# A change to a kernel

A Trainium2 kernel in Tile for eight cores. Each change is traced through the code before it is run; then its result is given, and at the end why.

## The reference

~~~python
import numpy as np
import jax
import jax.numpy as jnp
def _softmax(x, axis=-1):
    return jax.nn.softmax(x, axis=axis)
def _gelu(x):
    return jax.nn.gelu(x, approximate=True)
def _silu(x):
    return jax.nn.silu(x)
def _sigmoid(x):
    return jax.nn.sigmoid(x)
def _layernorm(x, axis=-1, eps=1e-05):
    m = jnp.mean(x, axis=axis, keepdims=True)
    v = jnp.var(x, axis=axis, keepdims=True)
    return (x - m) / jnp.sqrt(v + eps)
def _scatter_add(tgt, idx, src, axis=0):
    return tgt.at[idx].add(src)
def _segment_sum(src, seg, n):
    return jax.ops.segment_sum(src, seg, n)
kernel_name = 'mk_conv_preact_d2_conv_nhwc384_r4_81de7d'
def setup_float32(seed: int=0):
    np.random.seed(seed)
    _w = jnp.asarray
    def _rec_inputs():
        import jax
        import jax.numpy as jnp
        _gk = jax.random.key(0)
        x = -0.0001476 + 0.9999 * jax.random.normal(jax.random.fold_in(_gk, 1), (32, 56, 56, 96), jnp.float32)
        return x
    x = _rec_inputs()
    def _L0_conv_setup():
        import jax, jax.numpy as jnp
        import numpy as np
        B, H, W, C = (32, 56, 56, 96)
        HEADS, K, PAD, STRIDE = (12, 3, 1, 2)
        KK = K * K
        key = jax.random.key(0)
        ks = jax.random.split(key, 5)
        x = jax.random.normal(ks[0], (B, H, W, C), jnp.float32)
        W_v = jax.random.normal(ks[1], (C, C), jnp.float32) / np.float32(np.sqrt(C))
        W_a = jax.random.normal(ks[2], (C, KK * KK * HEADS), jnp.float32) / np.float32(np.sqrt(C))
        b_a = jnp.zeros((KK * KK * HEADS,), jnp.float32)
        W_o = jax.random.normal(ks[3], (C, C), jnp.float32) / np.float32(np.sqrt(C))
        b_o = jnp.zeros((C,), jnp.float32)
        return {'x': x, 'W_v': W_v, 'W_a': W_a, 'b_a': b_a, 'W_o': W_o, 'b_o': b_o}
    _L0_conv_all = _L0_conv_setup()
    _L0_conv_in = {k: v for k, v in _L0_conv_all.items() if k in ('W_v', 'W_a', 'b_a', 'W_o', 'b_o')}
    del _L0_conv_all
    def _L1_conv_setup():
        import jax, jax.numpy as jnp
        import numpy as np
        from jax import lax
        key = jax.random.key(0)
        k1, k2 = jax.random.split(key)
        x = jax.random.normal(k1, (16, 28, 28, 96), dtype=jnp.float32)
        w = jax.random.normal(k2, (3, 3, 96, 1), dtype=jnp.float32)
        return {'x': x, 'w': w}
    _L1_conv_all = _L1_conv_setup()
    _L1_conv_in = {k: v for k, v in _L1_conv_all.items() if k in ('w',)}
    del _L1_conv_all
    return {'x': x, 'L0_conv_W_v': _L0_conv_in['W_v'], 'L0_conv_W_a': _L0_conv_in['W_a'], 'L0_conv_b_a': _L0_conv_in['b_a'], 'L0_conv_W_o': _L0_conv_in['W_o'], 'L0_conv_b_o': _L0_conv_in['b_o'], 'L1_conv_w': _L1_conv_in['w']}
def reference_float32(x, L0_conv_W_v, L0_conv_W_a, L0_conv_b_a, L0_conv_W_o, L0_conv_b_o, L1_conv_w):
    import jax
    import jax.numpy as jnp
    def _L0_conv_ref(x, W_v, W_a, b_a, W_o, b_o):
        import jax, jax.numpy as jnp
        import numpy as np
        B, H, W, C = (32, 56, 56, 96)
        HEADS, K, PAD, STRIDE = (12, 3, 1, 2)
        KK = K * K
        b, hh, ww, c = x.shape
        hd = c // HEADS
        h, w = (-(-hh // STRIDE), -(-ww // STRIDE))
        scale = hd ** (-0.5)
        ii = (jnp.arange(h) * STRIDE)[:, None] + jnp.arange(K)
        jj = (jnp.arange(w) * STRIDE)[:, None] + jnp.arange(K)
        v = x @ W_v
        v_pad = jnp.pad(v, ((0, 0), (PAD, PAD), (PAD, PAD), (0, 0)))
        v_patch = v_pad[:, ii[:, :, None, None], jj[None, None, :, :], :]
        v_un = v_patch.transpose(0, 1, 3, 2, 4, 5).reshape(b, h * w, KK, HEADS, hd).transpose(0, 3, 1, 2, 4)
        x_pool = x.reshape(b, h, STRIDE, w, STRIDE, c).mean(axis=(2, 4))
        a = x_pool @ W_a + b_a
        a = a.reshape(b, h * w, HEADS, KK, KK).transpose(0, 2, 1, 3, 4)
        a = jax.nn.softmax(a * scale, axis=-1)
        out = jnp.einsum('bnpqk,bnpkd->bnpqd', a, v_un)
        out = out.transpose(0, 2, 3, 1, 4).reshape(b, h, w, K, K, c).transpose(0, 1, 3, 2, 4, 5)
        folded = jnp.zeros((b, hh + 2 * PAD, ww + 2 * PAD, c), x.dtype)
        folded = folded.at[:, ii[:, :, None, None], jj[None, None, :, :], :].add(out)
        y = folded[:, PAD:PAD + hh, PAD:PAD + ww, :]
        return y @ W_o + b_o
    def _L1_conv_ref(x, w):
        import jax, jax.numpy as jnp
        import numpy as np
        from jax import lax
        kh, kw, C, mult = w.shape
        w_clip = jnp.clip(w, -1.0, 1.0)
        binary_kernel = w_clip + lax.stop_gradient(jnp.sign(w_clip) - w_clip)
        k = binary_kernel.reshape(kh, kw, 1, C * mult)
        out = lax.conv_general_dilated(x, k, window_strides=(1, 1), padding='SAME', rhs_dilation=(1, 1), dimension_numbers=('NHWC', 'HWIO', 'NHWC'), feature_group_count=C)
        return out
    def _gn(v, G=32, eps=1e-05):
        B_, H_, W_, C_ = v.shape
        g = v.reshape(B_, H_, W_, G, C_ // G)
        m = jnp.mean(g, axis=(1, 2, 4), keepdims=True)
        s = jnp.var(g, axis=(1, 2, 4), keepdims=True)
        return ((g - m) / jnp.sqrt(s + eps)).reshape(v.shape)
    def _ln_c(v, eps=1e-06):
        m = jnp.mean(v, axis=-1, keepdims=True)
        s = jnp.var(v, axis=-1, keepdims=True)
        return (v - m) / jnp.sqrt(s + eps)
    def _ln_t(v, eps=1e-05):
        m = jnp.mean(v, axis=-1, keepdims=True)
        s = jnp.var(v, axis=-1, keepdims=True)
        return (v - m) / jnp.sqrt(s + eps)
    def _to_tokens(v):
        B_, H_, W_, C_ = v.shape
        return v.reshape(B_, H_ * W_, C_)
    def _from_tokens(t, like):
        return t.reshape(like.shape)
    x = x + _L0_conv_ref(_gn(x), L0_conv_W_v, L0_conv_W_a, L0_conv_b_a, L0_conv_W_o, L0_conv_b_o)
    x = x + _L1_conv_ref(_gn(x), L1_conv_w)
    return x
_drawn_inputs = setup_float32
def setup_float32(seed=0):
    import zlib
    import numpy as np
    out = dict(_drawn_inputs(seed))
    spreads = {'L0_conv_b_a': (0.0, 0.58), 'L0_conv_b_o': (0.0, 0.1)}
    factors = {}
    for name, (base, spread) in spreads.items():
        noise = np.random.default_rng([zlib.crc32(name.encode()), seed]).standard_normal(out[name].shape)
        drawn = base * np.exp(spread * noise) if base else spread * noise
        out[name] = jnp.asarray(drawn.astype(out[name].dtype))
    for name, factor in factors.items():
        out[name] = (out[name] * factor).astype(out[name].dtype)
    return out
def setup_inputs():
    return {k: jnp.asarray(v).astype(jnp.bfloat16) for k, v in setup_float32(0).items()}
def reference(**inputs):
    out = reference_float32(**{k: v.astype(jnp.float32) for k, v in inputs.items()})
    return jax.tree.map(lambda v: v.astype(jnp.bfloat16), out)
~~~

## The kernel

This version passes the check below.

~~~python
import numpy as np
from concourse import bass, mybir
from concourse.libnrt import (
    PhysicalAddress,
    get_dma_mask_from_physical,
    logical_to_physical_core_id,
)
BF = mybir.dt.bfloat16
F32 = mybir.dt.float32
AF = mybir.ActivationFunctionType
ALU = mybir.AluOpType
NIMG = 4
TLW = 9 * 512 + 16
NE = 492
def input_shard_spec():
    return {"x": (("core_a", "core_b", "hbm"), None, None, None)}
def V(ap, off, dims, p0=None, p1=None):
    a = ap[:] if p0 is None else ap[p0:p1]
    return bass.AP(a.tensor, a.offset + off, [a.ap[0]] + [list(d) for d in dims])
def _bf(a):
    import ml_dtypes
    return np.asarray(a, dtype=ml_dtypes.bfloat16)
NPR = 3
def kernel(tc, ins, outs):
    nc = tc.nc
    x, out = ins["x"], outs[0]
    w_v, w_a, b_a = ins["L0_conv_W_v"], ins["L0_conv_W_a"], ins["L0_conv_b_a"]
    w_o, b_o, w_c = ins["L0_conv_W_o"], ins["L0_conv_b_o"], ins["L1_conv_w"]
    rbuf = [
        nc.dram_tensor(f"rbuf{n}", [7, 56, 56, 96], BF) for n in range(NIMG)
    ]
    with (
        tc.sbuf_pool(name="const", bufs=1) as cp,
        tc.sbuf_pool(name="work", bufs=1) as wp,
        tc.psum_pool(name="ps", bufs=1) as pp,
        tc.collective(
            replica_groups=[list(range(8))],
            shared_outs=[rb[:] for rb in rbuf],
            sems=9,
        ) as tcc,
    ):
        nc.scalar.preload_act_table_set("natural_log_exp_and_others")
        ones = cp.tile([128, 192], BF, name="ones")
        nc.gpsimd.memset(ones[:], 1.0)
        mhalf = cp.tile([96, 1], F32, name="mhalf")
        nc.gpsimd.memset(mhalf[:], -0.5)
        X = [cp.tile([128, 14 * 192 + 32], BF, name=f"X{n}") for n in range(NIMG)]
        nc.vector.memset(X[0][:, 0:1360], 0.0)
        nc.gpsimd.memset(X[0][:, 1360:], 0.0)
        nc.vector.memset(X[1][:], 0.0)
        nc.vector.memset(X[2][:], 0.0)
        nc.gpsimd.memset(X[3][:], 0.0)
        def load(n, ib, q):
            q.dma_start(
                out=V(X[n], 0, [[192, 14], [1, 192]], 32 * ib, 32 * ib + 28),
                in_=x[n, 14 * ib : 14 * ib + 14, :, :].rearrange(
                    "r (j two) c -> j r (two c)", two=2
                ),
            )
        load(0, 0, nc.sync)
        load(0, 1, nc.scalar)
        load(0, 2, nc.sync)
        load(0, 3, nc.scalar)
        eye = np.eye(128, dtype=np.float32)
        mj = (np.arange(128) % 32 < 27).astype(np.float32)
        mi = (np.arange(128) < 96).astype(np.float32)
        big = 1.0e18
        pm = np.zeros((128, 96), np.float32)
        for h in range(12):
            for d in range(8):
                pm[h * 8 + d, d * 12 + h] = 1.0
        cpk = np.concatenate(
            [eye, np.concatenate([eye[:64, :64]] * 2, 0),
             np.diag(big * (1.0 - mj)), np.diag(big * (1.0 - mi)), pm], 1)
        CW = cpk.shape[1]
        cpk_d = nc.inline_tensor(_bf(cpk), name="cpk_d")
        cpkt = cp.tile([128, CW], BF, name="cpkt")
        nc.sync.dma_start(out=cpkt[:], in_=cpk_d[:, :])
        ident = cpkt[:, 0:128]
        i2 = cpkt[:, 128:192]
        bigj = cpkt[:, 192:320]
        bigi = cpkt[:, 320:448]
        pmt = cpkt[0:96, 448:544]
        grp = np.kron(np.eye(32), np.ones((3, 3))).astype(np.float32) / (56 * 56 * 3.0)
        fpk_d = nc.inline_tensor(
            np.concatenate([eye[:96, :96], grp], 1).astype(np.float32), name="fpk_d"
        )
        fpk = cp.tile([96, 192], F32, name="fpk")
        nc.scalar.dma_start(out=fpk[:], in_=fpk_d[:, :])
        identf = fpk[:, 0:96]
        grpm = fpk[:, 96:192]
        wa_st = cp.tile([97, 972], BF, name="wa_st")
        nc.sync.dma_start(out=wa_st[0:96, :], in_=w_a[:, :])
        nc.scalar.dma_start(out=wa_st[96:97, :], in_=b_a[:].unsqueeze(0))
        wv_st = cp.tile([96, 96], BF, name="wv_st")
        nc.scalar.dma_start(out=wv_st[:], in_=w_v[:, :])
        wo_st = cp.tile([96, 96], BF, name="wo_st")
        nc.sync.dma_start(out=wo_st[:], in_=w_o[:, :])
        bo_st = cp.tile([96, 1], BF, name="bo_st")
        nc.scalar.dma_start(out=bo_st[:], in_=b_o[:].unsqueeze(1))
        wc_st = cp.tile([96, 9], BF, name="wc_st")
        nc.scalar.dma_start(
            out=wc_st[:], in_=w_c.rearrange("kh kw c o -> c (kh kw o)")
        )
        for n in range(1, NIMG):
            for ib in range(4):
                load(n, ib, nc.sync)
        wa = cp.tile([97, 2 * NE], BF, name="wa")
        def wcp(dst, cnt, src):
            dims = [c for c in cnt]
            so, ss = src
            sz = 1
            ds = []
            for c in reversed(dims):
                ds.insert(0, [sz, c])
                sz *= c
            nc.scalar.activation(
                V(wa, dst, ds), V(wa_st, so, [[s, c] for s, c in zip(ss, dims)]),
                AF.Identity,
            )
        for qi, q in enumerate((4, 5, 7, 8)):
            wcp(qi * 108, (3, 3, 12), (q * 9, (1, 3, 81)))
        wcp(432, (2, 2, 12), (4, (1, 3, 81)))
        wcp(480, (12,), (8, (81,)))
        B0 = NE
        for qi, q in enumerate((3, 6)):
            wcp(B0 + qi * 72, (2, 3, 12), (q * 9 + 1, (1, 3, 81)))
        wcp(B0 + 144, (2, 3, 12), (27, (27, 3, 81)))
        wcp(B0 + 216, (2, 3, 12), (9, (9, 1, 81)))
        for qi, q in enumerate((1, 2)):
            wcp(B0 + 288 + qi * 72, (3, 2, 12), (q * 9 + 3, (1, 3, 81)))
        wcp(B0 + 432, (3, 12), (0, (1, 81)))
        wcp(B0 + 468, (2, 12), (3, (3, 81)))
        wv = cp.tile([96, 96], BF, name="wv")
        nc.scalar.activation(
            V(wv, 0, [[12, 8], [1, 12]]), V(wv_st, 0, [[1, 8], [8, 12]]), AF.Identity
        )
        def pair(name, shape, dt=BF, n=2, p=96):
            return [cp.tile([p] + shape, dt, name=f"{name}{k}") for k in range(n)]
        S = 17 * 96
        xn = pair("xn", [TLW])
        x1 = pair("x1", [TLW], p=128)
        xn2 = pair("xn2", [TLW], p=128, n=1)
        xp = pair("xp", [8 * 128 + 16], p=97)
        VT = pair("VT", [5 * S], p=128)
        PRs = pair("PR", [64 * 96], p=128, n=NPR)
        yb = pair("yb", [2 * 384 + 32], p=128)
        zer_d = nc.inline_tensor(_bf(np.zeros((1, 2 * S))), name="zer_d")
        def edges(t, eng):
            eng.memset(V(t, 0, [[1, 512]], 0, t.shape[0]), 0.0)
            eng.memset(V(t, 8 * 512, [[1, 528]], 0, t.shape[0]), 0.0)
            eng.memset(V(t, 512, [[32, 112], [30, 2], [1, 2]], 0, t.shape[0]), 0.0)
        bo = cp.tile([96, 1], F32, name="bo")
        wo = cp.tile([96, 96], BF, name="wo")
        wcs = cp.tile([96, 9], F32, name="wcs")
        wcn = cp.tile([96, 9], F32, name="wcn")
        diag = cp.tile([128, 10, 64], BF, name="diag")
        dfull = cp.tile([96, 10, 96], BF, name="dfull")
        def early_setup():
            edges(xn[0], nc.vector)
            for k in range(2):
                nc.gpsimd.memset(xp[k][96:97, :], 4.0)
                nc.gpsimd.memset(xp[k][0:96, 1024:], 0.0)
                nc.gpsimd.dma_start(
                    out=V(VT[k], 0, [[1, S]], 0, 1), in_=zer_d[:, 0:S]
                )
                nc.gpsimd.dma_start(
                    out=V(VT[k], 3 * S, [[1, 2 * S]], 127, 128), in_=zer_d[:, :]
                )
            edges(xn[1], nc.vector)
        def late_setup():
            for t in yb:
                nc.gpsimd.memset(t[:, 768:], 0.0)
            nc.gpsimd.tensor_scalar(wcs[:], wc_st[:], 0.0, None, op0=ALU.is_gt)
            nc.gpsimd.tensor_scalar(wcn[:], wc_st[:], 0.0, None, op0=ALU.is_lt)
            nc.gpsimd.tensor_tensor(wcs[:], wcs[:], wcn[:], op=ALU.subtract)
            nc.gpsimd.memset(diag[96:128, :, :], 0.0)
            for t in range(9):
                nc.gpsimd.tensor_scalar(
                    dfull[:, t, :], ident[0:96, 0:96], wcs[:, t : t + 1], None,
                    op0=ALU.mult,
                )
            nc.gpsimd.tensor_copy(out=dfull[:, 9, :], in_=ident[0:96, 0:96])
            nc.gpsimd.tensor_copy(out=diag[0:64, :, :], in_=dfull[0:64, :, 0:64])
            nc.gpsimd.memset(diag[64:96, :, 32:64], 0.0)
            nc.gpsimd.tensor_copy(out=diag[64:96, :, 0:32], in_=dfull[64:96, :, 64:96])
            for t in x1 + xn2:
                nc.gpsimd.memset(t[96:128, :], 0.0)
                edges(t, nc.gpsimd)
        def wsetup():
            nc.scalar.activation(bo[:], bo_st[:], AF.Identity)
            ps = pp.tile([96, 96], F32, name="wo_ps", tag="one", bufs=6)
            nc.tensor.matmul(ps[:], pmt, wo_st[:], start=True, stop=True)
            nc.scalar.activation(wo[:], ps[:], AF.Identity)
        gst = {}
        def gs1(key, st):
            ps = pp.tile([96, 2], F32, name="gs_ps", tag="one", bufs=6)
            nc.tensor.matmul(ps[:], grpm, st[:], start=True, stop=True)
            gst[key] = ps
        def gs2(key):
            ps = gst[key]
            m = wp.tile([96, 2], F32, name="gs_m", tag="gs_m", bufs=2)
            nc.vector.tensor_copy(out=m[:], in_=ps[:])
            v = wp.tile([96, 1], F32, name="gs_v", tag="gs_v", bufs=2)
            nc.vector.scalar_tensor_tensor(
                out=v[:], in0=m[:, 0:1], scalar=m[:, 0:1], in1=m[:, 1:2],
                op0=ALU.mult, op1=ALU.subtract,
            )
            nc.vector.tensor_scalar(v[:], v[:], -1.0, 1e-5, op0=ALU.mult, op1=ALU.add)
            s = cp.tile([96, 1], F32, name=f"gs_s{key}")
            nc.gpsimd.tensor_tensor(s[:], v[:], mhalf[:], op=ALU.pow)
            t = cp.tile([96, 1], F32, name=f"gs_t{key}")
            nc.vector.scalar_tensor_tensor(
                out=t[:], in0=m[:, 0:1], scalar=-1.0, in1=s[:],
                op0=ALU.mult, op1=ALU.mult,
            )
            gst[key] = (s, t)
        def interior(t, i0=0, ni=7):
            return V(t, (i0 + 1) * 512 + 2, [[32, 16 * ni], [1, 28]], 0, 96)
        def halos(t, lo=True, hi=True):
            if hi:
                nc.vector.tensor_copy(
                    out=V(t, 8 * 512, [[128, 4], [1, 96]], 0, 96),
                    in_=V(t, 512 + 32, [[128, 4], [1, 96]], 0, 96),
                )
            if lo:
                nc.vector.tensor_copy(
                    out=V(t, 256 + 32, [[128, 2], [1, 96]], 0, 96),
                    in_=V(t, 7 * 512 + 256, [[128, 2], [1, 96]], 0, 96),
                )
        grams = {}
        def gram(n):
            Xn = X[n]
            gr = pp.tile([128, 98], F32, name="gram", tag="one", bufs=6)
            for k in range(28):
                blk = Xn[:, k * 96 : k * 96 + 128]
                nc.tensor.matmul(
                    gr[:, 0:96], blk, Xn[:, k * 96 : k * 96 + 96],
                    start=(k == 0), stop=(k == 27), skip_group_check=True,
                )
                nc.tensor.matmul(
                    gr[:, 96:98], blk, ones[:, 0:2],
                    start=False, stop=(k == 27), skip_group_check=True,
                )
            grams[n] = gr
        def gstat(n):
            gr = grams[n]
            st = wp.tile([96, 2], F32, name="st", tag="st", bufs=4)
            junk = wp.tile([96, 96], F32, name="junk", tag="junkg", bufs=2)
            nc.vector.tensor_copy(out=st[:, 0:1], in_=gr[0:96, 96:97])
            nc.vector.scalar_tensor_tensor(
                out=junk[:], in0=gr[0:96, 0:96], scalar=1.0, in1=identf,
                op0=ALU.mult, op1=ALU.mult, accum_out=st[:, 1:2],
            )
            grams[n] = st
        def tposes(n, h):
            ni = 2 if h < 3 else 1
            ps = pp.tile([96, 1024], BF, name="xT_ps", tag="one", bufs=6)
            for u in range(4 * ni):
                k = 8 * h + u
                nc.tensor.transpose(
                    ps[:, u * 128 : u * 128 + 128], X[n][:, k * 96 : k * 96 + 96], ident
                )
            return ps
        def xevac(n, h, ps, dve=False):
            ni = 2 if h < 3 else 1
            s, t = gst[f"a{n}"]
            if dve:
                nc.vector.tensor_scalar(
                    interior(xn[n % 2], 2 * h, ni),
                    V(ps, 0, [[32, 16 * ni], [1, 28]], 0, 96),
                    s[:], t[:], op0=ALU.mult, op1=ALU.add,
                )
                return
            nc.scalar.activation(
                interior(xn[n % 2], 2 * h, ni),
                V(ps, 0, [[32, 16 * ni], [1, 28]]),
                AF.Identity, bias=t[:], scale=s[:],
            )
        def pooled(n, i0=0, i1=8):
            b = n % 2
            m = i1 - i0
            tmp = wp.tile([96, 8, 256], BF, name="ptmp", tag="ptmp", bufs=1)
            o = 512 * (1 + i0)
            nc.vector.tensor_tensor(
                tmp[:, i0:i1, :],
                V(xn[b], o, [[512, m], [1, 256]]),
                V(xn[b], o + 256, [[512, m], [1, 256]]),
                op=ALU.add,
            )
            nc.vector.tensor_tensor(
                V(xp[b], 128 * i0, [[128, m], [1, 128]], 0, 96),
                tmp[:, i0:i1, 0:128],
                tmp[:, i0:i1, 128:256],
                op=ALU.add,
            )
        def values(n, c):
            b = n % 2
            R0 = 5 * c
            nr = min(5, 17 - R0)
            for co in range(2):
                ps = pp.tile([128, 512], F32, name="v_ps", tag="one", bufs=6)
                for r in range(nr):
                    rr = R0 + r - 1
                    off = (rr // 2 + 1) * 512 + (2 * (rr % 2) + co) * 128 + 2
                    nc.tensor.matmul(
                        ps[:, r * 96 : r * 96 + 96],
                        xn[b][:, off : off + 128],
                        wv[:],
                        start=True, stop=True,
                    )
                nc.scalar.activation(
                    V(VT[b], (1 + co) * S + R0 * 96, [[1, nr * 96]]),
                    ps[:, 0 : nr * 96],
                    AF.Identity,
                )
        def shifts(n, R0=0, R1=17):
            b = n % 2
            w = (R1 - R0) * 96
            o = R0 * 96
            for p0, p1 in ((0, 112), (112, 127)):
                nc.sync.dma_start(
                    out=V(VT[b], 3 * S + o, [[S, 2], [1, w]], p0, p1),
                    in_=V(VT[b], S + o, [[S, 2], [1, w]], p0 + 1, p1 + 1),
                )
                nc.sync.dma_start(
                    out=V(VT[b], o, [[1, w]], p0 + 1, p1 + 1),
                    in_=V(VT[b], 2 * S + o, [[1, w]], p0, p1),
                )
        BT = ((0, 4), (4, 3))
        Es = {}
        TS = 2 * NE
        def logits(n, ii):
            b = n % 2
            bt = 0 if ii < 4 else 1
            i0, T = BT[bt]
            if ii == i0:
                Es[n, bt] = wp.tile([128, T, TS], BF, name=f"E{bt}", tag=f"E{bt}", bufs=2)
            e = Es[n, bt]
            def S_(di, dj):
                o = (ii + di) * 128 + 2 + dj
                return xp[b][:, o : o + 128]
            banks = (
                ((0, 432, S_(0, 0)), (432, 60, S_(1, 1))),
                ((432, 60, S_(1, 1)), (0, 216, S_(0, 1)), (216, 216, S_(1, 0))),
            )
            for bk, segs in enumerate(banks):
                ps = pp.tile([128, 512], F32, name="l_ps", tag="one", bufs=6)
                for o, w, lhs in segs:
                    nc.tensor.matmul(
                        ps[:, o : o + w], lhs, wa[:, bk * NE + o : bk * NE + o + w],
                        start=True, stop=True, skip_group_check=True,
                    )
                nc.scalar.activation(
                    e[:, ii - i0, bk * NE : bk * NE + NE], ps[:, 0:NE], AF.Exp,
                    scale=float(0.25 * 8.0 ** -0.5),
                )
        rs = {}
        def denoms(n, bt, t0=0, T=None):
            e = Es[n, bt]
            T = BT[bt][1] if T is None else T
            eo = t0 * TS
            dn = pp.tile([128, 512], F32, name="den", tag="one", bufs=6)
            o1, o3, o2, o0 = 0, 48 * T, 72 * T, 96 * T
            regs = (
                (o1, 4, 108, [k * 12 for k in range(9)], None),
                (o3, 2, 72, [NE + 288 + k * 12 for k in range(6)],
                 (36, [NE + 216 + k * 12 for k in range(3)])),
                (o2, 2, 72, [NE + k * 12 for k in range(6)],
                 (36, [NE + 144 + k * 12 for k in range(3)])),
                (o0, 1, 0, [432 + k * 12 for k in range(4)]
                 + [NE + 432 + k * 12 for k in range(5)], None),
            )
            for ro_, nq, qs, offs, extra in regs:
                lst = [(o, qs) for o in offs]
                if extra:
                    lst += [(o, extra[0]) for o in extra[1]]
                for k, (o, q_) in enumerate(lst):
                    nc.tensor.matmul(
                        dn[:, ro_ : ro_ + T * nq * 12].rearrange(
                            "p (t q h) -> p t q h", t=T, q=nq
                        ),
                        ident,
                        V(e, eo + o, [[TS, T], [q_, nq], [1, 12]]),
                        start=(k == 0 and ro_ == 0), stop=(k == len(lst) - 1),
                        skip_group_check=True,
                    )
            W = 108 * T
            masks = [(o2, 36 * T, bigj)]
            if bt == 1:
                masks += [(o3 + 24 * (T - 1), 24, bigi), (o0 + 12 * (T - 1), 12, bigi)]
            for mo, mw, mt in masks:
                nc.tensor.matmul(
                    dn[:, mo : mo + mw], mt, ones[:, 0:mw],
                    start=False, stop=True, skip_group_check=True,
                )
            lf = wp.tile([128, 432], F32, name="lf", tag="lf", bufs=2)
            r = wp.tile([128, 432], BF, name="r", tag="r", bufs=2)
            nc.scalar.activation(lf[:, 0:W], dn[:, 0:W], AF.Ln)
            nc.scalar.activation(r[:, 0:W], lf[:, 0:W], AF.Exp, scale=-1.0)
            rs[n, bt, t0] = r
        def normalise(n, bt, t0=0, T=None):
            e, r = Es[n, bt], rs[n, bt, t0]
            T = BT[bt][1] if T is None else T
            eo = t0 * TS
            o1, o3, o2, o0 = 0, 48 * T, 72 * T, 96 * T
            def norm(o, nq, nk, ro_):
                ap = V(e, eo + o, [[TS, T], [1, nq * nk * 12]])
                nc.vector.tensor_tensor(
                    ap, ap, V(r, ro_, [[12, T * nq], [0, nk], [1, 12]]), op=ALU.mult
                )
            norm(0, 4, 9, o1)
            norm(432, 1, 4, o0)
            norm(NE, 2, 6, o2)
            norm(NE + 144, 2, 3, o2)
            norm(NE + 216, 2, 3, o3)
            norm(NE + 288, 2, 6, o3)
            norm(NE + 432, 1, 5, o0)
            def addto(od, dd, os_, ds):
                a = V(e, eo + od, dd)
                nc.vector.tensor_tensor(a, a, V(e, eo + os_, ds), op=ALU.add)
            addto(108 + 72, [[TS, T], [216, 2], [1, 36]],
                  NE + 144, [[TS, T], [36, 2], [1, 36]])
            addto(216 + 24, [[TS, T], [36, 6], [1, 12]],
                  NE + 216, [[TS, T], [12, 6], [1, 12]])
            addto(324 + 96, [[TS, T], [1, 12]], NE + 432, [[TS, T], [1, 12]])
            addto(NE + 72 + 24, [[TS, T], [36, 2], [1, 12]],
                  NE + 444, [[TS, T], [12, 2], [1, 12]])
            addto(NE + 288 + 72 + 48, [[TS, T], [1, 24]],
                  NE + 468, [[TS, T], [1, 24]])
        sms, yTs = {}, {}
        def products(n, ii):
            VTb = VT[n % 2]
            bt = 0 if ii < 4 else 1
            e, eo = Es[n, bt], (ii - BT[bt][0]) * TS
            PR = PRs[(7 * n + ii) % NPR]
            r0 = 2 * ii * 96
            def prod(po, nq, ncc, nr, cs0, rofs, eofs):
                w = nq * ncc * nr
                nc.vector.tensor_tensor(
                    V(PR, po, [[1, w * 96]]),
                    V(VTb, cs0 * S + r0 + rofs * 96,
                      ([[0, nq]] if nq > 1 else []) + [[S, ncc], [1, nr * 96]]),
                    V(e, eo + eofs, [[12, w], [0, 8], [1, 12]]),
                    op=ALU.mult,
                )
            prod(0, 4, 3, 3, 0, 0, 0)
            prod(3456, 2, 2, 3, 3, 0, NE)
            prod(3456 + 1152, 2, 3, 2, 0, 3, NE + 288)
            prod(3456 + 2304, 1, 2, 2, 3, 3, 432)
        P1 = [(k * 96, 864, 4, 0, 1) for k in range(9)]
        P2 = [(3456 + k * 96, 576, 2, 1, 2) for k in range(6)]
        P3 = [(4608 + k * 96, 576, 2, 2, 1) for k in range(6)]
        P4 = [(5760 + k * 96, 96, 1, 3, 1) for k in range(4)]
        HALF = (P1[:5] + P2[:3] + P3[:2] + P4[:2], P1[5:] + P2[3:] + P3[2:] + P4[2:])
        def ysum(n, ii):
            PR = PRs[(7 * n + ii) % NPR]
            ps = pp.tile([128, 2, 512], F32, name="y_ps", tag="y", bufs=1)
            for k in range(max(len(h) for h in HALF)):
                for c in range(2):
                    if k >= len(HALF[c]):
                        continue
                    o, qs, nq, c0, cs = HALF[c][k]
                    for r in range(2):
                        nc.tensor.matmul(
                            V(ps, r * 512 + c0 * 96, [[cs * 96, nq], [1, 96]],
                              64 * c, 64 * c + 64),
                            i2[64 * r : 64 * r + 64, :],
                            V(PR, o, [[qs, nq], [1, 96]], 64 * r, 64 * r + 64),
                            start=(k == 0), stop=(k == len(HALF[c]) - 1),
                            tile_position=(64 * r, 64 * c),
                            skip_group_check=True,
                        )
            nc.scalar.activation(
                yb[ii % 2][:, 0:768].rearrange("p (r f) -> p r f", r=2),
                ps[:, :, 0:384],
                AF.Identity,
            )
        def yflip(n, ii):
            y = yb[ii % 2]
            ps = pp.tile([128, 512], F32, name="yf_ps", tag="one", bufs=6)
            for cls in range(4):
                for r in range(2):
                    o = r * 384 + cls * 96
                    nc.tensor.matmul(
                        ps[:, cls * 128 + 64 * r : cls * 128 + 64 * r + 64],
                        y[:, o : o + 128],
                        i2,
                        start=True, stop=True, skip_group_check=True,
                    )
            yT = wp.tile([96, 512], BF, name="yT", tag="yT", bufs=2)
            nc.scalar.activation(yT[:], ps[0:96, :], AF.Identity)
            yTs[n, ii] = yT
        def project(n, ii):
            b = n % 2
            if ii == 0:
                sms[n] = wp.tile([96, 2, 7], F32, name="x1s", tag="x1s", bufs=2)
            sums = sms[n]
            yT = yTs[n, ii]
            px = pp.tile([96, 512], F32, name="px", tag="one", bufs=6)
            nc.tensor.matmul(
                px[:], wo[:], yT[:], start=True, stop=False, skip_group_check=True
            )
            for c in range(4):
                k = 4 * ii + c
                nc.tensor.matmul(
                    px[:, c * 128 : c * 128 + 128],
                    X[n][:, k * 96 : k * 96 + 96],
                    ident,
                    start=False, stop=True, skip_group_check=True,
                )
            src = V(px, 0, [[32, 16], [1, 28]])
            nc.scalar.activation(
                interior(x1[b], ii, 1), src, AF.Identity,
                bias=bo[:], accum_out=sums[:, 0, ii : ii + 1],
            )
            junk = wp.tile([96, 448], BF, name="junk2", tag="junk2", bufs=2)
            nc.scalar.activation(
                junk[:].rearrange("p (a j) -> p a j", j=28), src, AF.Square,
                bias=bo[:], accum_out=sums[:, 1, ii : ii + 1],
            )
        def cstats(n):
            st = wp.tile([96, 2], F32, name="st2", tag="st", bufs=4)
            nc.vector.tensor_reduce(
                out=st[:], in_=sms[n][:], axis=mybir.AxisListType.X, op=ALU.add
            )
            gs1(f"c{n}", st)
        def cnorm(n):
            b = n % 2
            gs2(f"c{n}")
            s, t = gst[f"c{n}"]
            nc.vector.tensor_scalar(
                interior(xn2[0]), interior(x1[b]), s[:], t[:], op0=ALU.mult, op1=ALU.add
            )
            halos(xn2[0])
        obs = {}
        def taps(n, ii, cls):
            ro, co = cls // 2, cls % 2
            for tap in range(9):
                r_, c_ = ro + tap // 3 - 1, co + tap % 3 - 1
                yield xn2[0], (
                    (ii + 1 + r_ // 2) * 512
                    + (2 * (r_ % 2) + c_ % 2) * 128
                    + 2 + c_ // 2
                )
            yield x1[n % 2], (ii + 1) * 512 + cls * 128 + 2
        def convw(n, ii):
            if ii == 0:
                obs[n] = wp.tile([128, 7 * 384], BF, name="ob", tag="ob", bufs=2)
            ps = pp.tile([128, 512], F32, name="cw_ps", tag="one", bufs=6)
            for cls in range(4):
                for tap, (src, o) in enumerate(taps(n, ii, cls)):
                    nc.tensor.matmul(
                        ps[:, cls * 96 : cls * 96 + 96],
                        src[0:96, o : o + 128],
                        dfull[:, tap, :],
                        start=(tap == 0), stop=(tap == 9), skip_group_check=True,
                    )
            nc.scalar.activation(
                obs[n][:, ii * 384 : ii * 384 + 384], ps[:, 0:384], AF.Identity
            )
        def conv(n, ii, ev=None):
            b = n % 2
            if ii == 0:
                obs[n] = wp.tile([128, 7 * 384], BF, name="ob", tag="ob", bufs=2)
            ob = obs[n]
            ps = [
                pp.tile([128, 512], F32, name="c_ps", tag="one", bufs=6) for _ in range(2)
            ]
            for cls in range(4):
                ro, co = cls // 2, cls % 2
                for tap in range(10):
                    if tap < 9:
                        r_, c_ = ro + tap // 3 - 1, co + tap % 3 - 1
                        o = (
                            (ii + 1 + r_ // 2) * 512
                            + (2 * (r_ % 2) + c_ % 2) * 128
                            + 2 + c_ // 2
                        )
                        src = xn2[0]
                    else:
                        o = (ii + 1) * 512 + cls * 128 + 2
                        src = x1[b]
                    for g in range(2):
                        w = 64 - 32 * g
                        nc.tensor.matmul(
                            ps[g][:, cls * w : cls * w + w],
                            src[64 * g : 64 * g + 64, o : o + 128],
                            diag[64 * g : 64 * g + 64, tap, 0:w],
                            start=(tap == 0), stop=(tap == 9),
                            tile_position=(64 * g, 0),
                            skip_group_check=True,
                        )
            for g in range(2):
                w = 64 - 32 * g
                dst = V(ob, ii * 384 + 64 * g, [[96, 4], [1, w]])
                src = V(ps[g], 0, [[w, 4], [1, w]])
                if ev is not None and g == 0:
                    nc.vector.tensor_copy(out=dst, in_=src)
                else:
                    nc.scalar.activation(dst, src, AF.Identity)
        IMG = 56 * 56 * 96
        ROW = 56 * 96
        def pieces(n, ob, rbase, r0, nr):
            for ib in range(4):
                a = 14 * ib + r0
                yield (
                    rbase[a : a + nr, :, :].rearrange("r (j two) c -> j r (two c)", two=2),
                    V(ob, r0 * 192, [[192, nr], [1, 192]], 32 * ib, 32 * ib + 28),
                )
        def send(n, sem, r0=0, nr=14):
            ob = obs[n]
            for arm in tc.SwitchCoreId([mybir.EngineType.Pool, mybir.EngineType.SP], n=256):
                rank = arm.logical % 8
                dst = logical_to_physical_core_id(
                    arm.logical - rank, arm.node_id_4 & 1, trn_type="TRN2"
                )
                if rank == 0:
                    if n == 0:
                        tcc.wait_entry_barrier(synchronizes=[rbuf[0][:]])
                    for d, s_ in pieces(n, ob, out[n], r0, nr):
                        nc.sync.dma_start(out=d, in_=s_)
                else:
                    pa = PhysicalAddress.from_phys(dst)
                    mask = get_dma_mask_from_physical(arm.pa.phys, dst)
                    for d, s_ in pieces(n, ob, rbuf[n][rank - 1], r0, nr):
                        tcc.remote_dma(
                            d, s_, remote_sem=tcc.sems[sem], pid=pa.pnc,
                            routing_id=pa.rid, dma_engine_mask=mask,
                        )
        def recv(n, sem, r0=0, nr=14):
            for arm in tc.SwitchCoreId([mybir.EngineType.Pool, mybir.EngineType.SP], n=256):
                rank = arm.logical % 8
                me = arm.pa.phys
                if rank:
                    continue
                total = 0
                for r in range(1, 8):
                    src = logical_to_physical_core_id(
                        arm.logical + r, arm.node_id_4 & 1, trn_type="TRN2"
                    )
                    total += 4 * bin(get_dma_mask_from_physical(src, me)).count("1")
                tcc.wait_inc(tcc.sems[sem], total, acquire=[rbuf[n][:]])
                oo, rr = out[n + 4], rbuf[n][0]
                w = IMG // 16 if nr == 14 else nr * ROW // 16
                for ib in range(1 if nr == 14 else 4):
                    a = (14 * ib + r0) * ROW
                    nc.sync.dma_start(
                        out=bass.AP(oo.tensor, oo.offset + a, [[w, 16], [4 * IMG, 7], [1, w]]),
                        in_=bass.AP(rr.tensor, rr.offset + a, [[w, 16], [IMG, 7], [1, w]]),
                    )
        ENG = {mybir.EngineType.PE, mybir.EngineType.Activation, mybir.EngineType.DVE}
        def lead():
            early_setup()
            gram(0)
            gstat(0)
            gs1("a0", grams[0])
            gs2("a0")
            for h in range(4):
                xevac(0, h, tposes(0, h), dve=(h % 2 == 1))
                if h == 0:
                    halos(xn[0], lo=False)
                if h == 1:
                    pooled(0, 0, 3)
            halos(xn[0], hi=False)
            pooled(0, 3, 8)
            logits(0, 0)
            logits(0, 1)
            values(0, 0)
            values(0, 1)
            shifts(0, 0, 10)
            denoms(0, 0, 0, 2)
            logits(0, 2)
            logits(0, 3)
            values(0, 2)
            values(0, 3)
            shifts(0, 10, 17)
            denoms(0, 0, 2, 2)
            late_setup()
            wsetup()
            normalise(0, 0, 0, 2)
            gram(1)
        def prep(m, step):
            if step == 0:
                for h in range(4):
                    xevac(m, h, tposes(m, h), dve=(h % 2 == 1))
            if step == 1:
                halos(xn[m % 2])
                pooled(m)
                for c in range(4):
                    values(m, c)
                shifts(m)
                logits(m, 0)
            if step == 2:
                for j in (1, 2, 3):
                    logits(m, j)
            if step == 3:
                denoms(m, 0)
                logits(m, 4)
            if step == 4:
                logits(m, 5)
                logits(m, 6)
            if step == 5:
                normalise(m, 0)
                denoms(m, 1)
        def slot(n, ii):
            products(n, ii)
            prev = (n, ii - 1) if ii else (n - 1, 6)
            if prev[0] >= 0:
                yflip(*prev)
            ysum(n, ii)
            if n > 0 and ii >= 3:
                split = (0, 2, 5, 7, 7) if n == NIMG - 1 else (0, 1, 3, 5, 7)
                for j in range(split[ii - 3], split[ii - 2]):
                    conv(n - 1, j)
            if prev[0] >= 0:
                project(*prev)
            if n > 0:
                if ii == 1:
                    cstats(n - 1)
                if ii == 2:
                    cnorm(n - 1)
            if n == 0:
                if ii == 0:
                    gstat(1)
                    gs1("a1", grams[1])
                    gs2("a1")
                    logits(0, 4)
                    logits(0, 5)
                    normalise(0, 0, 2, 2)
                    gram(2)
                if ii == 1:
                    logits(0, 6)
                    denoms(0, 1)
                    gram(3)
                if ii == 3:
                    gstat(2)
                    gs1("a2", grams[2])
                if ii == 4:
                    gs2("a2")
                    gstat(3)
                    gs1("a3", grams[3])
                if ii == 5:
                    gs2("a3")
                if ii > 0:
                    prep(1, ii - 1)
            elif n + 1 < NIMG:
                prep(n + 1, ii)
            if ii == 2:
                normalise(n, 1)
        with tc.manual_schedule(engines=ENG):
            lead()
        def slots(n, a, b):
            with tc.manual_schedule(engines=ENG):
                for ii in range(a, b):
                    slot(n, ii)
        for n in range(NIMG):
            slots(n, 0, 2)
            if n > 1:
                recv(n - 2, n - 2)
            if n < NIMG - 1:
                slots(n, 2, 7)
                if n > 0:
                    send(n - 1, n - 1)
        slots(n, 2, 4)
        send(n - 1, 2, 0, 4)
        slots(n, 4, 5)
        recv(n - 1, 2, 0, 4)
        send(n - 1, 3, 4, 6)
        slots(n, 5, 6)
        recv(n - 1, 3, 4, 6)
        send(n - 1, 4, 10, 4)
        slots(n, 6, 7)
        with tc.manual_schedule(engines=ENG):
            yflip(n, 6)
            project(n, 6)
            cstats(n)
            cnorm(n)
        recv(n - 1, 4, 10, 4)
        for c in range(4):
            with tc.manual_schedule(engines=ENG):
                for ii in range(2 * c, min(7, 2 * c + 2)):
                    if ii % 2:
                        conv(n, ii, ev=True)
                    else:
                        convw(n, ii)
            send(n, 5 + c, 4 * c, 4 if c < 3 else 2)
            if c:
                recv(n, 4 + c, 4 * (c - 1), 4)
        recv(n, 8, 12, 2)
~~~

## The check

Each version is built for the chip and then run in the instruction-level simulator with its race detector on. The run must end, and the outputs must be finite and agree with the reference within bounds. A version can fail by a data race, a semaphore race, a deadlock, NaN or inf, wrong values, a read of memory that it has not written, or a refusal by the build. The simulator fills memory that was never written with NaN and refuses most reads of bytes that still belong to an earlier tile. Tile gives a tile its slot at its first write; tiles of one tag take their slots in the order in which the code first writes them, while other ready work may be reordered; a deadlock over slots is found when the kernel is built.

## Change 1, to the kernel above

~~~diff
--- before.py
+++ after.py
@@ -1,5 +1,6 @@
 import numpy as np
 from concourse import bass, mybir
+from concourse.kernels.custom_comms import collective
 from concourse.libnrt import (
     PhysicalAddress,
     get_dma_mask_from_physical,
@@ -21,6 +22,9 @@
     import ml_dtypes
     return np.asarray(a, dtype=ml_dtypes.bfloat16)
 NPR = 3
+SHIFT = 12.0
+SUM_MAX = 1.0e13
+FORCE = 0.0
 def kernel(tc, ins, outs):
     nc = tc.nc
     x, out = ins["x"], outs[0]
@@ -33,17 +37,25 @@
         tc.sbuf_pool(name="const", bufs=1) as cp,
         tc.sbuf_pool(name="work", bufs=1) as wp,
         tc.psum_pool(name="ps", bufs=1) as pp,
-        tc.collective(
+    ):
+        flags = cp.tile([128, 8, 16], F32, name="flags")
+        counts = cp.tile([128, 16], F32, name="counts")
+        exchange = tc.collective(
             replica_groups=[list(range(8))],
-            shared_outs=[rb[:] for rb in rbuf],
-            sems=9,
-        ) as tcc,
-    ):
+            shared_outs=[rb[:] for rb in rbuf] + [flags[:]],
+            sems=10,
+        )
+        tcc = exchange.__enter__()
         nc.scalar.preload_act_table_set("natural_log_exp_and_others")
         ones = cp.tile([128, 192], BF, name="ones")
         nc.gpsimd.memset(ones[:], 1.0)
         mhalf = cp.tile([96, 1], F32, name="mhalf")
         nc.gpsimd.memset(mhalf[:], -0.5)
+        shift = cp.tile([128, 1], F32, name="shift")
+        nc.gpsimd.memset(shift[:], SHIFT)
+        onesf = cp.tile([128, 1], F32, name="onesf")
+        nc.gpsimd.memset(onesf[:], 1.0)
+        nc.gpsimd.memset(counts[:], 0.0)
         X = [cp.tile([128, 14 * 192 + 32], BF, name=f"X{n}") for n in range(NIMG)]
         nc.vector.memset(X[0][:, 0:1360], 0.0)
         nc.gpsimd.memset(X[0][:, 1360:], 0.0)
@@ -330,6 +342,8 @@
         BT = ((0, 4), (4, 3))
         Es = {}
         TS = 2 * NE
+        exact = {"on": False}
+        checked = [0, 0]
         def logits(n, ii):
             b = n % 2
             bt = 0 if ii < 4 else 1
@@ -344,15 +358,57 @@
                 ((0, 432, S_(0, 0)), (432, 60, S_(1, 1))),
                 ((432, 60, S_(1, 1)), (0, 216, S_(0, 1)), (216, 216, S_(1, 0))),
             )
+            pss = []
             for bk, segs in enumerate(banks):
                 ps = pp.tile([128, 512], F32, name="l_ps", tag="one", bufs=6)
-                for o, w, lhs in segs:
+                pss.append(ps)
+                for k, (o, w, lhs) in enumerate(segs):
                     nc.tensor.matmul(
                         ps[:, o : o + w], lhs, wa[:, bk * NE + o : bk * NE + o + w],
-                        start=True, stop=True, skip_group_check=True,
+                        start=(k == 0 or not exact["on"]), stop=True,
+                        skip_group_check=True,
                     )
+                if exact["on"]:
+                    continue
                 nc.scalar.activation(
                     e[:, ii - i0, bk * NE : bk * NE + NE], ps[:, 0:NE], AF.Exp,
+                    bias=shift[:], scale=float(0.25 * 8.0 ** -0.5),
+                )
+            if not exact["on"]:
+                return
+            M = wp.tile([128, 108], F32, name="M", tag="M", bufs=1)
+            M2 = wp.tile([128, 60], F32, name="M2", tag="M2", bufs=1)
+            Mb = wp.tile([128, 108], BF, name="Mb", tag="Mb", bufs=1)
+            for dst, bk, o, nq, nk in (
+                (M[:, 0:48], 0, 0, 4, 9),
+                (M[:, 48:72], 1, 0, 2, 6),
+                (M2[:, 0:24], 1, 144, 2, 3),
+                (M2[:, 24:48], 1, 216, 2, 3),
+                (M[:, 72:96], 1, 288, 2, 6),
+                (M[:, 96:108], 1, 432, 1, 5),
+                (M2[:, 48:60], 0, 432, 1, 4),
+            ):
+                nc.vector.tensor_reduce(
+                    out=dst.rearrange("p (q h) -> p q h", h=12),
+                    in_=V(pss[bk], o, [[nk * 12, nq], [1, 12], [12, nk]]),
+                    axis=mybir.AxisListType.X, op=ALU.max,
+                )
+            nc.vector.tensor_copy(out=Mb[:, 0:48], in_=M[:, 0:48])
+            nc.vector.tensor_tensor(Mb[:, 48:108], M[:, 48:108], M2[:], op=ALU.max)
+            for bk, o, nq, nk, mo in (
+                (0, 0, 4, 9, 0), (0, 432, 1, 5, 96),
+                (1, 0, 2, 6, 48), (1, 144, 2, 3, 48),
+                (1, 216, 2, 3, 72), (1, 288, 2, 6, 72), (1, 432, 1, 5, 96),
+            ):
+                nc.tensor.matmul(
+                    V(pss[bk], o, [[nk * 12, nq], [12, nk], [1, 12]]),
+                    exact["nident"],
+                    V(Mb, mo, [[12, nq], [0, nk], [1, 12]]),
+                    start=False, stop=True, skip_group_check=True,
+                )
+            for bk in range(2):
+                nc.scalar.activation(
+                    e[:, ii - i0, bk * NE : bk * NE + NE], pss[bk][:, 0:NE], AF.Exp,
                     scale=float(0.25 * 8.0 ** -0.5),
                 )
         rs = {}
@@ -399,6 +455,28 @@
             nc.scalar.activation(lf[:, 0:W], dn[:, 0:W], AF.Ln)
             nc.scalar.activation(r[:, 0:W], lf[:, 0:W], AF.Exp, scale=-1.0)
             rs[n, bt, t0] = r
+            if exact["on"]:
+                return
+            ok = wp.tile([128, 432], BF, name="ok", tag="ok", bufs=1)
+            nc.vector.scalar_tensor_tensor(
+                out=ok[:, 0:W], in0=dn[:, 0:W], scalar=SUM_MAX, in1=r[:, 0:W],
+                op0=ALU.is_lt, op1=ALU.is_gt,
+                accum_out=counts[:, checked[0] : checked[0] + 1],
+            )
+            checked[0] += 1
+            checked[1] += 128 * W - 20 * 36 * T - (32 * 36 - 5 * 12 if bt == 1 else 0)
+        def verdict():
+            tot = wp.tile([128, 1], F32, name="tot", tag="tot", bufs=1)
+            nc.vector.tensor_reduce(
+                out=tot[:], in_=flags[:], axis=mybir.AxisListType.XY, op=ALU.add
+            )
+            ps = pp.tile([1, 1], F32, name="tot_ps", tag="one", bufs=6)
+            nc.tensor.matmul(ps[:], tot[:], onesf[:], start=True, stop=True)
+            bad = cp.tile([1, 1], mybir.dt.int32, name="bad")
+            nc.vector.tensor_scalar(
+                bad[:], ps[:], float(8 * checked[1]) + FORCE, None, op0=ALU.not_equal
+            )
+            return bad
         def normalise(n, bt, t0=0, T=None):
             e, r = Es[n, bt], rs[n, bt, t0]
             T = BT[bt][1] if T is None else T
@@ -519,16 +597,18 @@
                 junk[:].rearrange("p (a j) -> p a j", j=28), src, AF.Square,
                 bias=bo[:], accum_out=sums[:, 1, ii : ii + 1],
             )
+        def ckey():
+            return "f" if exact["on"] else "c"
         def cstats(n):
             st = wp.tile([96, 2], F32, name="st2", tag="st", bufs=4)
             nc.vector.tensor_reduce(
                 out=st[:], in_=sms[n][:], axis=mybir.AxisListType.X, op=ALU.add
             )
-            gs1(f"c{n}", st)
+            gs1(f"{ckey()}{n}", st)
         def cnorm(n):
             b = n % 2
-            gs2(f"c{n}")
-            s, t = gst[f"c{n}"]
+            gs2(f"{ckey()}{n}")
+            s, t = gst[f"{ckey()}{n}"]
             nc.vector.tensor_scalar(
                 interior(xn2[0]), interior(x1[b]), s[:], t[:], op0=ALU.mult, op1=ALU.add
             )
@@ -762,7 +842,12 @@
                 slots(n, 2, 7)
                 if n > 0:
                     send(n - 1, n - 1)
+            if n == NIMG - 2:
+                tcc.remote_dma_broadcast_einops(
+                    flags[:], counts[:], remote_sem=tcc.sems[9], repeat="R p f -> S p R f"
+                )
         slots(n, 2, 4)
+        tcc.wait_inc(tcc.sems[9], 16, acquire=[flags[:]])
         send(n - 1, 2, 0, 4)
         slots(n, 4, 5)
         recv(n - 1, 2, 0, 4)
@@ -772,6 +857,7 @@
         send(n - 1, 4, 10, 4)
         slots(n, 6, 7)
         with tc.manual_schedule(engines=ENG):
+            bad = verdict()
             yflip(n, 6)
             project(n, 6)
             cstats(n)
@@ -788,3 +874,47 @@
             if c:
                 recv(n, 4 + c, 4 * (c - 1), 4)
         recv(n, 8, 12, 2)
+        exchange.__exit__(None, None, None)
+        flag = nc.values_load(
+            bad[:], skip_runtime_bounds_check_because="it is only compared with zero"
+        )
+        with tc.If(flag > 0):
+            fin = nc.dram_tensor("fin", [NIMG, 56, 56, 96], BF)
+            fout = nc.dram_tensor("fout", [8 * NIMG, 56, 56, 96], BF)
+            exact["on"] = True
+            nident = wp.tile([128, 128], BF, name="nident", tag="nident", bufs=1)
+            nc.vector.tensor_scalar(nident[:], ident, -1.0, None, op0=ALU.mult)
+            exact["nident"] = nident[:]
+            for n in range(NIMG):
+                with tc.manual_schedule(engines=ENG):
+                    for h in range(4):
+                        xevac(n, h, tposes(n, h))
+                    halos(xn[n % 2])
+                    pooled(n)
+                    for c in range(4):
+                        values(n, c)
+                    shifts(n)
+                    for ii in range(7):
+                        logits(n, ii)
+                    for bt in range(2):
+                        denoms(n, bt)
+                        normalise(n, bt)
+                    for ii in range(7):
+                        products(n, ii)
+                        ysum(n, ii)
+                        yflip(n, ii)
+                        project(n, ii)
+                    cstats(n)
+                    cnorm(n)
+                    for ii in range(7):
+                        conv(n, ii)
+                for d, s_ in pieces(n, obs[n], fin[n], 0, 14):
+                    nc.sync.dma_start(out=d, in_=s_)
+            collective(
+                tc, "AllGather", ALU.bypass, [list(range(8))], [fin[:]], [fout[:]]
+            )
+            for k in range(8):
+                nc.sync.dma_start(
+                    out=out[4 * k : 4 * k + 4].rearrange("a b c d -> (a b) (c d)"),
+                    in_=fout[4 * k : 4 * k + 4].rearrange("a b c d -> (a b) (c d)"),
+                )
~~~

### Trace

1. The hunks, in order.
 - Import of `collective`, plus constants `SHIFT`, `SUM_MAX`, `FORCE`.
 - `tc.collective` becomes a manual `__enter__`/`__exit__`. `flags` [128,8,16] joins `shared_outs`, and the semaphores go from 9 to 10.
 - New const tiles `flags`, `counts`, `shift` and `onesf`.
 - `logits` gains `bias=shift[:]` and an exact branch with tags `M`, `M2`, `Mb`.
 - `denoms` gains a DVE count with tag `ok`. `verdict` uses tags `tot`, `one` and tile `bad`.
 - `cstats`/`cnorm` use `ckey()`.
 - A broadcast on `sems[9]` after image 2's slots, and `wait_inc(…, 16)` after `slots(n, 2, 4)`.
 - `verdict()` is called before the last `yflip`.
 - An exit, a `values_load`, and a `tc.If` with a full recompute and an AllGather.

2. Does the shift break the softmax? `E = exp(scale*l + 12)`, and the denominators carry the same e^12 (about 1.63e5). The factor cancels through `r = exp(-ln dn)`. Nine terms give dn near 1.5e6, so r is near 7e-7, and both are ordinary bf16 values. At masked places dn is 1e18 plus that, so the weight is about 1.6e-13, still nothing beside the tolerance. `shift` is memset whole on Pool before its first use, and a [128,1] bias is what ACTIVATE takes, as the Trainium skill's ScalarE page states. The values hold.

3. Does the count equal the constant? `ok = (dn < 1e13) > r`. An unmasked place has 1 > 7e-7, which is 1. A masked place has 0 > 1e-18, which is 0. `bigj` covers 36T columns (72T to 108T) on partitions with p%32 ≥ 27, which are 20 partitions. `bigi` covers 24+12 columns on 32 partitions. The overlap is the last 12 columns on partitions 123–127, or 60. The code subtracts `20*36*T` and `32*36 - 5*12`, so it agrees.

4. Could padding partitions spoil it? Partitions with p%32 in 28..31 read `xp` edge columns, which are zeros or halo copies, with row 96 at 4.0. The last trip ii=6, di=1, dj=1 reads columns 899..1026. `xp[k][0:96, 1024:]` is zeroed and row 96 is memset over all columns. In the unmasked columns their dn is finite and of the same size, so there they count as 1 as the constant assumes.

5. Column indices of `counts`: image 0 makes three calls (T = 2, 2, 3), and images 1, 2 and 3 make two each, nine in all, so indices 0..8 of 16. The rest are zero from `memset(counts[:], 0.0)`. Image 3's calls come in `prep(3, 3)` and `prep(3, 5)` inside `slots(2, 2, 7)`, before the broadcast is written. The broadcast reads `counts`, so Tile orders it after those DVE writes.

6. Exactness: per partition W sums to 756 per image, 3024 per core, at most 24192 over eight cores. Over 128 partitions this is at most about 3.1 million, below 2^24. The fp32 sums can be exact, so `not_equal` yields 0 and the branch is not taken. `accum_out` overwrites: `gstat` uses the same instruction on an uninitialised `st` column and needs a plain sum.

7. Operands of the new DVE op: one PSUM input (`dn`) and one SBUF input (`r`). The Trainium skill's PSUM page allows at most one PSUM tensor input. The output is SBUF bf16 and the accumulator fp32. `verdict`'s matmul takes SBUF fp32 `tot` and `onesf` into PSUM [1,1]; DVE reads that into int32 SBUF. These are legal forms.

8. Does the new DVE read of `dn` collide with ScalarE's read? The DVE op reads `r`, which ScalarE writes after its `Ln` read of the same bank. The chain orders them, and the next user of the bank waits for release.

9. Slot deadlock on `one`? `dn` gains a reader inside the same function, so it is released before any later code needs its slot. In `prep(m, 5)` DVE waits for `r`, whose PE and ACT predecessors all stand earlier in code. `tot_ps` is written and read within `verdict`. `ok` and `tot` are used by DVE in order, with PE reading `tot` once. No wait points forward.

10. Space, in bytes per partition, each tile rounded to 32. Old const: small tiles, `X`, `cpkt`, `fpk` and weights to `wv` 28608; five TLW tiles 46240; `xp` 4160; `VT` 32640; `PR` 36864; `yb` 3200; `bo`, `wo`, `wcs`, `wcn`, `diag`, `dfull` 3552; `gs_s`/`gs_t` 512. Sum 155776. Old work: `gs_m`, `gs_v`, `st`, `junkg` 1024; `ptmp` 4096; `E0` 15744; `E1` 11808; `lf` 3456; `r` 1728; `yT` 2048; `x1s` 128; `junk2` 1792; `ob` 10752. Sum 52576, total 208352.
 New: `flags` 512, `counts` 64, `shift` and `onesf` 64, `M` 448, `M2` 256, `Mb` 224, `ok` 864, `tot` and `bad` 64, `nident` 256, the `f` keys 256. Sum 3008, total 211360. Against about 208 KiB, about 212,800, it leaves about 1,500. It fits, unless the library `collective` takes SBUF, which the printed lines do not show.

11. The flag exchange. Indices 0..8 stay as before and 9 is within `sems=10`. Every core broadcasts before its wait, so no cycle of cores arises. The wait of 16 fits eight senders with two increments each; the broadcast's increment count is in a builder not printed. `flags` has no other writer and no local access before `acquire=[flags[:]]`, and `verdict` stands after it. Being the only tile of its tag in the const pool, it never was another tile's.

12. Does a sender reach a peer not yet entered? The only explicit `wait_entry_barrier` is in rank 0's arm at n=0. Other ranks already issue `remote_dma` without one printed, so whatever guards them lies in the builder. This cannot be settled from the lines.

13. The exact branch, which still must build. Logit bank 1 starts with (432,60) under `start=True`, and the later segments find clear bits and overwrite; the `nident` matmul then adds −max. `M` 48:72, 72:96 and 96:108 pair with `M2` 0:24, 24:48 and 48:60, correctly. Two `one` banks are held by `pss`, of six. Keys `f0`..`f3` give new tile names. The tiles `X`, `gst["a…"]`, `wa`, `VT` and `diag`, read there, are const and written. The code order in each image has every producer before its consumer.

14. `bad` is written by DVE before `values_load`, and the total is common to all cores, so the branch would be taken alike everywhere. The `collective` inside `tc.If` comes after `exchange.__exit__`, so the two exchanges do not nest.

15. Weighing: no certain fault appears. The riskiest new access is the remote write of `flags`, closed by `tcc.wait_inc(tcc.sems[9], 16, acquire=[flags[:]])` before `verdict`. What remains open is builder behaviour: the broadcast's increments, a collective under `If`, and about 1,500 spare bytes. The forecast is a pass, with a build refusal as the likeliest alternative.

Verdict before the run: it passes the check (chance of passing: 68 in 100).

### Result

The version passed the check.

## Why change 1 passed

A near version gave wrong values:

~~~text
AssertionError: relative error 9.121249e-02 > 2e-2
assert 0.09121248914820836 < 0.02
~~~

From that version to this one:

~~~diff
--- before.py
+++ after.py
@@ -363,8 +363,9 @@
                 ps = pp.tile([128, 512], F32, name="l_ps", tag="one", bufs=6)
                 pss.append(ps)
-                for o, w, lhs in segs:
+                for k, (o, w, lhs) in enumerate(segs):
                     nc.tensor.matmul(
                         ps[:, o : o + w], lhs, wa[:, bk * NE + o : bk * NE + o + w],
-                        start=True, stop=True, skip_group_check=True,
+                        start=(k == 0 or not exact["on"]), stop=True,
+                        skip_group_check=True,
                     )
                 if exact["on"]:
@@ -396,5 +397,5 @@
             nc.vector.tensor_tensor(Mb[:, 48:108], M[:, 48:108], M2[:], op=ALU.max)
             for bk, o, nq, nk, mo in (
-                (0, 0, 4, 9, 0), (0, 432, 1, 4, 96),
+                (0, 0, 4, 9, 0), (0, 432, 1, 5, 96),
                 (1, 0, 2, 6, 48), (1, 144, 2, 3, 48),
                 (1, 216, 2, 3, 72), (1, 288, 2, 6, 72), (1, 432, 1, 5, 96),
@@ -464,5 +465,5 @@
             )
             checked[0] += 1
-            checked[1] += 128 * W - 20 * 36 * T - (32 * 36 if bt == 1 else 0)
+            checked[1] += 128 * W - 20 * 36 * T - (32 * 36 - 5 * 12 if bt == 1 else 0)
         def verdict():
             tot = wp.tile([128, 1], F32, name="tot", tag="tot", bufs=1)
~~~

It could break most easily where an exact integer count decides whether the recompute under `tc.If(flag > 0)` runs. `bigj` and `bigi` overlap on the last 12 columns of partitions 123 to 127, 60 elements. The line `32 * 36 - 5 * 12 if bt == 1` counts them once. The constant per core is 387072 - 20160 - 4368 = 362544, over eight cores 2900352, so `not_equal` gives 0 and the fast result stands.

The near version subtracted `32 * 36`, short by 60 in each of four `bt == 1` calls: 240 per core, 1920 in all. Its flag was therefore set, by arithmetic from the code, and the recompute overwrote `out`. There every segment had `start=True`. By the Trainium skill's PSUM page such a matmul clears the written-bits of its whole bank. In bank 0 the segment at 432 cleared columns 0 to 431; in bank 1 the last cleared 0 to 215 and 432 to 491. The `start=False` `nident` matmul then overwrote those logits with the negated maximum, equal for every key. Those weights were finite but wrong, which fits the message's 9.121249e-02. `start=(k == 0 or not exact["on"])` keeps the later segments from clearing the earlier segments' bits, so the subtraction accumulates. The third differing line, `(0, 432, 1, 5, 96)`, only extends the subtraction to columns 480 to 491, which `denoms`, `normalise` and `products` never read. With the flag 0 this corrected recompute is not run.

On a chip. No chip run of this version is shown, and a pass in the simulator leaves that open.

The trace in hindsight. The forecast was right. Step 3 decided it, by recounting the overlap of 60; step 13 also closed the `start` rule that the near version broke.
False: step 10, "`E1` 11808": 5904 bytes round to 5920, twice 11840, so the total is 211392 and about 1,400 are spare.
False: step 4, "zeros or halo copies": with dj=1, p%32 = 31 reads column 34, an interior column of the next 32-column group; the value is finite, so the count holds.
Steps 11 and 12 rested on unprinted builder lines. Settled facts close the first: this `repeat=` push, into the SBUF tile `flags`, adds 2 per sender, 16 in all, and `wait_inc` holds later accesses of `flags`. The pass settles step 12's peer entry for the simulator, and for the build the space and the collective under `tc.If`, which with the flag 0 is not executed.

To carry over. When an exact count selects a fallback path, recount overlapping masks, and trace that fallback separately for bank-wide `start` clears, since a correct count leaves it unexecuted.
